# A change to a kernel

A Trainium2 kernel in raw Bass. Each change is traced through the code before it is run; then its result is given, and at the end why.

## The inputs

From the reference program:

~~~python
kernel_name = 'mk_sandwich_d1_jaxref_r8_e87f48'
~~~

The reference program's inputs, by name, type and shape:

~~~text
L0_attn_hidden_states: float32 [1, 2048, 256]
L0_attn_Wqkv_w: float32 [4096, 256]
L0_attn_Wqkv_b: float32 [4096]
L0_attn_lambda_q1: float32 [128]
L0_attn_lambda_k1: float32 [128]
L0_attn_lambda_q2: float32 [128]
L0_attn_lambda_k2: float32 [128]
L0_attn_subln_w: float32 [256]
L0_attn_out_w: float32 [256, 2048]
L0_attn_out_b: float32 [256]
L0_ffn_SU_ug: float32 [256]
L0_ffn_SU_dp: float32 [1024]
L0_ffn_Wscale_ug: float32 [2048]
L0_ffn_Wscale_dp: float32 [256]
L0_ffn_W_up: float32 [1024, 256]
L0_ffn_W_gate: float32 [1024, 256]
L0_ffn_W_down: float32 [256, 1024]
~~~

## The kernel

This version passes the check below. Parts that the changes do not touch are left out, as marked.

~~~python
import math
from collections import deque
from contextlib import ExitStack
from dataclasses import dataclass
import concourse.bass as bass
from concourse import mybir
F32 = mybir.dt.float32
F32R = mybir.dt.float32r
F16 = mybir.dt.float16
ALU = mybir.AluOpType
ACT = mybir.ActivationFunctionType
X = mybir.AxisListType.X
P = 128
SEQ = 2048
HID = 256
D = 128
NQH = 16
NKH = 8
GROUPS = NKH // 2
INTER = 1024
JT = INTER // 128
TILES = SEQ // P
CT = HID // P
LAMBDA_INIT = 0.8 - 0.6 * math.exp(-0.3 * 1)
SCALE = float(D) ** -0.5
EPS = 1e-5
BANK = 512
QB = BANK // P
DUOS = TILES
ALL_DUOS = GROUPS * DUOS
CHUNKS = 5
NS = 4
WORK_BANKS = 8 - NS
E1_ROOM = 10 * BANK
E2_ROOM = 7 * BANK
PT_ROOM = 6 * BANK
TURNS = 8
HALF_MAX = 32768.0
O_UNIT = 2048.0
MASKED = -1e30
LOWEST = -3e38
HIGHEST = 3e38
K_CHUNKS = SEQ // BANK
V_UNITS = TILES // 2
K_COL = NQH
SUBLN_COL = K_COL + NKH
WS_COL = SUBLN_COL + CT
SU_COL = WS_COL + 2 * JT
SUD_COL = SU_COL + CT
COLS = SUD_COL + JT
PAIR_ORDER = (3, 7, 4, 2, 5, 1, 6, 0)
LAST_ORDER = (0, 7, 1, 6, 2, 5, 3, 4)
FIRST_HALF = 3
QUERY_AT = 3
LATE_FIRST = False
GATED_EARLY = 8
FIRST_STEPS = (
# ... lines 58 to 66 left out
WITH_GATED = {
# ... lines 68 to 76 left out
AHEAD = {}
BY_VECTOR = ()
QUEUE_LAGS = {"Z": 1}
SCALAR_LAGS = {}
VECTOR_LAGS = {"Z": 1, "F": 1, "FH": 1, "U": 1}
FFN_CHUNKS = SEQ // BANK
Z_COLS = (0, 3 * BANK, BANK, 2 * BANK)
def chunk_tiles(c):
    return (2 * c, 2 * c + 1, TILES - 2 - 2 * c, TILES - 1 - 2 * c)
def pair_of(u):
    return (LAST_ORDER if u // (DUOS // 2) == GROUPS - 1 else PAIR_ORDER)[u % (DUOS // 2)]
def chunk_blocks(i):
    n = i + 1
    k = -(-n // QB)
    return [n // k + (c < n % k) for c in range(k)]
def first_key(i, c):
    return P * sum(chunk_blocks(i)[:c])
def duo_chunks(d):
    out = []
    e = 2 * pair_of(d // 2) + d % 2
    for n, (i, s) in enumerate(sorted(((TILES - 1 - e, 0), (e, 1)))):
        blocks = chunk_blocks(i)
        for c, b in enumerate(blocks):
            out.append((2 * d + n, s, i, c, b * P, c + 1 == len(blocks)))
    assert len(out) == CHUNKS
    return out
LAG = {"ACT": 0.17, "DVE": 0.14, "POOL": 0.1, "SP": 0.0}
SCORE_US, VALUE_US = 0.00136, 0.00257
@dataclass
class Op:
# ... lines 107 to 112 left out
    lag: float = 0.0
def ring(widths, room, restart=None):
    at, placed, live, blockers = 0, [], [], []
    for q, w in enumerate(widths):
        if q == restart:
            at = room // 2
        if at + w > room:
            at = 0
        blockers.append([x for x, a, b in live if a < at + w and at < b])
        live = [(x, a, b) for x, a, b in live if not (a < at + w and at < b)] + [(q, at, at + w)]
        placed.append(at)
        at += w
    return placed, blockers
def chunk_widths():
    return [c[4] for d in range(ALL_DUOS) for c in duo_chunks(d)]
def score_use(d, m, j):
    return CHUNKS * (2 * d + m) + j
def plan():
# ... lines 131 to 134 left out
    steps, orders, done = [], {e: [] for e in ("ACT", "DVE", "POOL", "SP")}, set()
# ... lines 136 to 141 left out
    def duo_of(q):
        return divmod(q, CHUNKS)
    def add(line, engine, kind, what, us, after, rank, lag=0.0):
        waiting.setdefault((engine, line), deque()).append(
            (count[0], Op(engine, kind, what, us, tuple(after), rank, lag)))
        count[0] += 1
    def spawn(kind, what):
# ... lines 149 to 170 left out
                        add("H", "ACT", "SPLIT", (d, jj), 0.19 + 0.00083 * ww, [("POOL", "MIX", (d, jj))], 2)
                        add("L", "DVE", "SPLIT", (d, jj), 0.13 + 0.00104 * ww, [("ACT", "SPLIT", (d, jj))], 2)
                        add("T", "SP", "SPLIT", (d, jj), 0.3 + 0.002 * ww, [("DVE", "SPLIT", (d, jj))] + room, 0, 2.2)
        elif kind == "PV":
            o, last = duo_chunks(what[0])[what[1]][0], duo_chunks(what[0])[what[1]][5]
            if last:
                add("P", "ACT", "SQ", o, 0.37, [pe] + ([("DVE", "VE", o - 4)] if o >= 4 else []), 0)
                add("N", "DVE", "VE", o, 0.13, [("ACT", "SQ", o)], 0)
                add("N", "POOL", "OT", o, 0.55, [("DVE", "VE", o)] + ([("DVE", "OL", o - 4)] if o >= 4 else []), 0)
                add("R", "ACT", "OH", o, 0.37, [("POOL", "OT", o)] + ([("SP", "OX", o - 4)] if o >= 4 else []), 0)
                add("R", "DVE", "OL", o, 0.4, [("ACT", "OH", o)], 0)
                add("X", "SP", "OX", o, 1.2, [("DVE", "OL", o)] + ([("PE", "OP", o - 4)] if o >= 4 else []), 0, 2.2)
        elif kind == "OP":
            add("Q", "DVE", "OP", what, 0.4, [pe], 1)
            if what % (2 * DUOS) >= 2 * DUOS - 2 and what // (2 * DUOS) + 1 < GROUPS:
                steps_of("WO", (what // (2 * DUOS) + 1, next(ch[1] for ch in duo_chunks(what // 2) if ch[0] == what)))
            tile = next(ch[2] for ch in duo_chunks(what // 2) if ch[0] == what)
            add("D", "SP", "OP", what, 0.1, [("DVE", "OP", what)], 1)
        elif kind == "QP":
            add("Q", "ACT", "QP", what, 0.37, [pe], 0)
# ... lines 191 to 212 left out
        elif kind in ("WQ", "WK", "WV"):
# ... lines 214 to 243 left out
                need = [("DVE", "OP", last_visit[chunk_tiles(c)[x]]) for x in (2 * half, 2 * half + 1)] if part == 0 \
# ... lines 245 to 283 left out
    def steps_of(kind, what):
        steps.append((kind, what))
        spawn(kind, what)
    def output_users(what):
        g, s = what
        if g == 0:
            return []
        return [o for o in range(2 * DUOS * g - 2, 2 * DUOS * g)
                if next(ch[1] for ch in duo_chunks(o // 2) if ch[0] == o) == s]
# ... lines 293 to 325 left out
                [x for c in range(2) for x in norm_steps(c, (0, 1, "add", 2, 3))]
# ... lines 327 to 365 left out
            return [("SP", "OX", what), ("DVE", "WO", (what // (2 * DUOS), tile_part(what)))]
# ... lines 367 to 385 left out
        if kind in ("G", "U"):
# ... lines 387 to 390 left out
        if kind in ("N", "DB") and what[0:1] == (2,) if kind == "N" else kind == "DB":
            return [("DVE", "OP", 2 * ALL_DUOS - 9)]
        return []
    def tile_part(o):
        return next(ch[1] for ch in duo_chunks(o // 2) if ch[0] == o)
    def pe_us(kind, what):
        if kind == "S":
            return SCORE_US * duo_chunks(what[0])[what[1 + 1]][4] + 0.01
        if kind == "PV":
            return VALUE_US * duo_chunks(what[0])[what[1]][4] + 0.02
        if kind == "IDLE":
            return 0.11 * what
        return {"OP": 0.66, "OV": 0.12, "QP": 0.71, "K": 1.41, "V": 1.42, "X": 0.44, "Z": 0.45, "F": 0.47, "G": 1.41,
                "U": 1.41, "CV": 0.12}.get(kind, 0.0)
    def bank_use(kind, what):
        return ("PV", duo_chunks(what[0])[what[1]][0]) if kind == "PV" else (kind, what)
    def may_start(kind, what):
        if any(x not in done for x in needs(kind, what)):
            return False
        use = bank_use(kind, what)
        if kind in evicted and use not in bank_of:
            last = min(latest, key=lambda x: x[0])[1]
            if last is not None and (*evicted[last[0]].split(), last[1]) not in done:
                return False
        return True
    def start_pe():
        for stream in (outputs, scores, norms, folds, products, gated) if LATE_FIRST else \
                (scores, outputs, norms, folds, products, gated):
            while stream and pe_us(*stream[0]) == 0.0 and may_start(*stream[0]):
                steps_of(*stream.popleft())
            if stream and may_start(*stream[0]) and pe_us(*stream[0]) > 0.0:
                kind, what = stream.popleft()
                use = bank_use(kind, what)
                if kind in evicted:
                    if use not in bank_of:
                        bank_of[use] = min(range(len(latest)), key=lambda b: latest[b][0])
                    held = kind == "PV" and not duo_chunks(what[0])[what[1]][5]
                    latest[bank_of[use]] = (10 ** 6 if held else len(steps), use)
                steps_of(kind, what)
                us = pe_us(kind, what)
                free_at["PE"] = now[0] + us
                busy["PE"] += us
                ending.append((now[0] + us + 0.12, count[0], ("PE", kind, what)))
                ending.append((now[0] + us, count[0] + 0.5, None))
                count[0] += 1
                return True
        return False
    def start(engine):
# ... lines 439 to 446 left out
        _, _, op = min(heads, key=lambda x: x[:2])
        line = next(line for (e, _), line in waiting.items() if e == engine and line and line[0][1] is op)
        line.popleft()
        orders[engine].append((op.kind, op.what))
# ... lines 451 to 475 left out
        done.update(name for at, _, name in ending if at <= now[0] + 1e-9 and name)
# ... lines 477 to 481 left out
def norm_steps(c, parts):
    return [("NA", (c, half)) if part == "add" else ("N", (c, part, half)) for part in parts for half in range(2)]
# ... lines 484 to 503 left out
def with_lags(steps, lags):
    placed = []
    for n, (kind, what) in enumerate(steps):
        lag = lags.get(kind, 0)
        placed.append((n + lag + (0.25 if lag else 0), (kind, what)))
    return [step for _, step in sorted(placed, key=lambda p: p[0])]
def placer(nc, first, end=229344):
    at = [first]
    def place(name, shape, dt=F32):
        size = 4
        for n in shape[1:]:
            size *= n
        made = nc.alloc_sbuf_tensor_at(name, shape, dt, offset=at[0])
        at[0] += -(-size // 32) * 32
        assert at[0] <= end, (name, at[0])
        return made
    place.at = lambda: at[0]
    return place
def build(nc, hidden, w_qkv, w_o, cols, rows, lams, w_ug, w_d, out):
    x_tiles = hidden[0].rearrange("(t p) c -> p t c", p=P)
    out_tiles = out[0].rearrange("(t p) c -> p t c", p=P)
    steps, orders, _, _ = plan()
# ... lines 526 to 531 left out
    with ExitStack() as whole:
        def semaphores(stack, *names):
            return [stack.enter_context(nc.semaphore(n)) for n in names]
        whole.enter_context(nc.allow_non_contiguous_dma(reason="short columns of biases and scales"))
        S = [whole.enter_context(nc.psum_tensor(f"score_bank{b}", [P, BANK], F32)) for b in range(NS)]
        T = [whole.enter_context(nc.psum_tensor(f"turn_bank{b}", [P, BANK], F32)) for b in range(2)]
        O = whole.enter_context(nc.psum_tensor("sum_bank", [P, BANK], F32))
        R = whole.enter_context(nc.psum_tensor("proj_bank", [P, BANK], F32))
# ... lines 540 to 547 left out
        with ExitStack() as att:
# ... lines 549 to 624 left out
            def raw_w(f):
                return w_raw[:, f % 2, :].rearrange("p (ct n) -> p ct n", ct=CT)
# ... lines 627 to 629 left out
            def wug(f, co):
                return ((k_hi[:, co, 3 * BANK:], k_lo[:, co, 3 * BANK:]),
                        (spare[:, 12 + co, :], spare[:, 14 + co, :]),
                        (wq_hi[:, co, :], wq_lo[:, co, :]),
                        (spare[:, 10 + co, :], w3_lo[:, co, :]))[f]
# ... lines 635 to 653 left out
            def in_halves(jt, c):
                return jt >= 6 or (c % 2 == 1 and jt < 2)
            def h_source(c, jt, ap):
                return ap.rearrange("p (a n) -> p a n", a=2) if in_halves(jt, c) else ap
            def h_tile(c, jt, lo, tt):
                ap = h_of(c, jt)[lo]
                if in_halves(jt, c):
                    return ap[:, tt // 2, tt % 2 * P:(tt % 2 + 1) * P]
                return ap[:, tt * P:(tt + 1) * P]
# ... lines 663 to 685 left out
            (rows_landed, lam_landed, cols_landed, w_landed, ident_base, ident_ready, mask_ready, stat_step,
             stats_ready, rstd_step, rstd_ready, xn_act, xn_dve, lam_dots, lam_exps, lam_step, lam_ready, b_ready, w_hi, w_lo,
             s_full, s_act, s_dve, t_full, t_hi, t_lo, r_full, r_hi, r_free, kv_full, kv_act, kv_dve, v_lo,
             neg_ready, sums_ready, ratio_step, ratio_ready, gain_ready, e2_scaled, e2_act, p_pool, p_hi, p_lo, pv_done, o_hi, o_lo,
             msq_ready, rms_step, rms_ready) = semaphores(
                att, "rows_landed", "lam_landed", "cols_landed", "w_landed", "ident_base", "ident_ready", "mask_ready",
                "stat_step", "stats_ready", "rstd_step", "rstd_ready", "xn_act", "xn_dve", "lam_dots", "lam_exps", "lam_step",
# ... lines 693 to 696 left out
            (had_step, had_ready, scales_ready, folded_ready, wt_hi_ready, wt_lo_ready, xr_landed, n_step, n_scaled, n_added, n_pool,
             y_rstd, z_rstd, z_ready, wsd_landed, wd_landed, wd_pool, wd_dve, g_full, u_full, g_act, h_ready,
             h_hi_ready, h_lo_ready, d_full, d_half_ready, d_sum_ready, d_stats, d_aggr, d_var, d_centred, d_rstd, d_final) = semaphores(
# ... lines 700 to 702 left out
                "d_sum_ready", "d_stats", "d_aggr", "d_var", "d_centred", "d_rstd", "d_final")
            ones_ready, sq_ready, bound_full, bound_read, bound_step, scale_ready, bv_ready, eps_step, eps_ready = semaphores(
                att, "ones_ready", "sq_ready", "bound_full", "bound_read", "bound_step", "scale_ready", "bv_ready",
                "eps_step", "eps_ready")
            oq_ready, o_full, o_read, o_step, so_ready = semaphores(
                att, "oq_ready", "o_full", "o_read", "o_step", "so_ready")
            turned_o = semaphores(att, *[f"turned_o{n}" for n in range(4)])
# ... lines 710 to 728 left out
                    tile = next(ch[2] for ch in duo_chunks(what // 2) if ch[0] == what)
                    first_visit[what] = tile not in seen
                    seen.add(tile)
                    last_visit[tile] = what
                    if first_visit[what]:
                        last_first_visit = what
            neg_use = {}
            for d in range(ALL_DUOS):
                for m in range(2):
                    for o, _, _, c, _, last in duo_chunks(d):
                        if last and c > 0:
                            neg_use[o, m] = len(neg_use)
            scaled_by_act = {x: n for n, x in enumerate([x for k, x in orders["ACT"] if k == "E2"])}
            scaled_by_pool = {x: n for n, x in enumerate([x for k, x in orders["POOL"] if k == "E2"])}
            WORK = (T[0], T[1], R, O)
# ... lines 744 to 756 left out
            def bank_for(*use):
                return WORK[bank_of[use]]
            def wait_turned(eng, q):
                eng.wait_ge(turned[q % TURNS], 16 * (q // TURNS + 1))
            def e1_of(q, w):
                return e1_all[:, e1_places[q]:e1_places[q] + w]
            def e2_of(q, w):
                return e2_all[:, e2_places[q]:e2_places[q] + w]
            def halves_of(q, w):
                at = 2 * e2_places[q]
                return p16[:, at:at + w], p16[:, at + w:at + 2 * w], p16[:, at:at + 2 * w]
            def tile_of(o):
                return next(ch[1:3] for ch in duo_chunks(o // 2) if ch[0] == o)
# ... lines 770 to 777 left out
            def q_cols(i):
                return (i % 2) * P
            def first_q_token(u, s):
                first = 2 * pair_of(u)
                return (TILES - 2 - first) * P if s == 0 else first * P
            block = att.enter_context(nc.Block())
            @block.sync
            def _(sp):
# ... lines 786 to 796 left out
                def load_input(c):
                    a, b = chunk_tiles(c)[0], chunk_tiles(c)[2]
                    sp.dma_start(z[:, 0:2, :], x_tiles[:, a:a + 2, :]).then_inc(xr_landed, 16)
                    sp.dma_start(z[:, 2:4, :], x_tiles[:, b:b + 2, :]).then_inc(xr_landed, 16)
                outputs_split = {g: 0 for g in range(GROUPS)}
                for kind, what in orders["SP"] + with_lags(tail, QUEUE_LAGS):
# ... lines 803 to 813 left out
                    elif kind == "OX":
                        o = what
                        sp.wait_ge(o_lo, o + 1)
                        if o >= 4:
                            sp.wait_ge(r_full, r_use["OP", o - 4] + 1)
                        sp.dma_start_transpose(oT16[:, o % 4, :].rearrange("p (b n) -> p b n", n=P), o16[:, o % 4, :])\
                          .then_inc(turned_o[o % 4], 16)
                    elif kind == "WV":
                        sp.wait_ge(w_lo, max(w_use[x, what] for x in ("WQ", "WK", "WV") if (x, what) in w_use) + 1)
                        if ("WQ", what) in w_use:
                            sp.wait_ge(w_lo, w_use["WQ", what] + 1)
                        sp.dma_start(w_raw[:, 0, :], w_o[what]).then_inc(w_landed, 16)
                    elif kind == "WO":
                        g = what[0]
                        outputs_split[g] += 1
                        if outputs_split[g] == 2:
                            sp.wait_ge(w_lo, max(w_use["WO", (g, s)] for s in range(2)) + 1)
                            if g + 1 < GROUPS:
                                sp.dma_start(w_raw[:, :, :], w_qkv[g + 1]).then_inc(w_landed, 16)
# ... lines 833 to 835 left out
                    elif kind == "OP" and what == last_first_visit:
                        sp.wait_ge(r_free, r_use["OP", last_first_visit] + 1)
                        sp.dma_start(wsd_row[:, :], rows[GROUPS + 1:GROUPS + 2, :].broadcast_to([P, HID]))\
                          .then_inc(wsd_landed, 16)
# ... lines 840 to 858 left out
            def _(pe):
                def free_bank(*use):
                    last = before[use]
                    if last and last[0] == "CV":
                        pe.wait_ge(bound_read, last[1] + 1)
                    elif last and last[0] == "OV":
                        pe.wait_ge(o_read, last[1] + 1)
                    elif last and last[0] in ("Z", "F", "X"):
                        pe.wait_ge(t_lo, t_use[last] + 1)
                    elif last and last[0] in ("QP", "OP"):
                        pe.wait_ge(r_free, r_use[last] + 1)
                    elif last and last[0] in ("K", "V"):
                        pe.wait_ge(kv_dve, kv_use[last] + 1)
                    elif last and last[0] == "DN":
                        pe.wait_ge(d_sum_ready, last[1] + 1)
                    elif last:
                        pe.wait_ge(o_lo, last[1] + 1)
                    return bank_for(*use)
                def score_bank(k):
                    if k >= NS:
                        pe.wait_ge(s_act, k - NS + 1)
                        pe.wait_ge(s_dve, k - NS + 1)
                    return S[k % NS]
                pe.wait_ge(ident_ready, 1)
                for kind, what in steps:
# ... lines 884 to 895 left out
                    elif kind == "S":
# ... lines 897 to 914 left out
                        if d % 2 == 0:
                            pe.wait_ge(r_free, r_use["QP", (d // 2, s, m)] + 1)
                        pe.matmul(bank[:, 0:w], ql, kh, start=False, stop=True).then_inc(s_full, 1)
                    elif kind == "CV":
                        pe.wait_ge(sq_ready, 2 * what + 1)
# ... lines 920 to 924 left out
                    elif kind == "PV":
# ... lines 926 to 932 left out
                        for b in range(w // P):
# ... lines 934 to 938 left out
                            mm = pe.matmul(bank[:, 0:HID], lo, v16[:, kt, 0, :], start=False, stop=(kt == i))
                        mm.then_inc(pv_done, 1)
                    elif kind == "K":
                        g, m, c = what
# ... lines 943 to 1066 left out
            def _(act):
                def exponential(d, m, j):
# ... lines 1069 to 1075 left out
                    if m == 0 and e1_blockers[q]:
                        act.wait_ge(p_lo, max(e1_blockers[q]) + 1)
                    if m == 1:
                        for x in e2_blockers[q]:
                            wait_turned(act, x)
                    e = e1_of(q, w) if m == 0 else e2_of(q, w)
                    act.activation(e, S[k % NS][:, 0:w], ACT.Exp, bias=negmx[:, d % 2, m, s:s + 1],
                                   scale=-1.0 if alone else 1.0, accum_out=ssum[:, d % 4, s, m, c:c + 1]).then_inc(s_act, 1)
                act.dma_start(x_in[:, 2:4, :], x_tiles[:, 2:4, :]).then_inc(x_landed[0], 16)
                act.dma_start(x_in[:, 6:8, :], x_tiles[:, 6:8, :]).then_inc(x_landed[1], 16)
                act.dma_start(w_raw[:, :, 0:BANK], w_qkv[0][:, :, 0:BANK]).then_inc(w_landed, 16)
                act.dma_start(x_in[:, 12:16, :], x_tiles[:, 12:16, :]).then_inc(x_landed[3], 16)
                for kind, what in orders["ACT"] + with_lags(tail, SCALAR_LAGS):
                    if kind == "E":
                        exponential(*what)
                    elif kind == "E2":
# ... lines 1092 to 1094 left out
                        act.wait_ge(ratio_ready, o + 1)
                        act.activation(e, e, ACT.Copy, scale=ratio[:, d % 4, s:s + 1]).then_inc(e2_act, 1)
                    elif kind == "SPLIT":
                        d, j = what
                        o, s, _, _, w, _ = duo_chunks(d)[j]
                        q = CHUNKS * d + j
                        act.wait_ge(gain_ready, o + 1)
                        act.wait_ge(p_pool, q + 1)
                        act.activation(halves_of(q, w)[0], e1_of(q, w), ACT.Copy,
                                       scale=gain[:, d % 4, s:s + 1]).then_inc(p_hi, 1)
                    elif kind == "SQ":
                        o = what
                        act.wait_ge(pv_done, max(CHUNKS * (o // 2) + j for j, ch in enumerate(duo_chunks(o // 2))
                                                 if ch[0] == o) + 1)
                        if o >= 4:
                            act.wait_ge(rms_step, o - 3)
                        act.activation(o_half[:, o % 2, :], bank_for("PV", o)[:, 0:HID], ACT.Square,
                                       scale=float(2 * D) ** -0.5 / O_UNIT, accum_out=msq[:, o % 4:o % 4 + 1])\
                           .then_inc(msq_ready, 1)
                    elif kind == "OH":
                        o = what
                        act.wait_ge(rms_ready, o + 1)
                        if o >= 4:
                            act.wait_ge(turned_o[o % 4], 16 * (o // 4))
                        act.activation(o16[:, o % 4, 0:HID], bank_for("PV", o)[:, 0:HID], ACT.Copy,
                                       scale=rms[:, o % 4:o % 4 + 1]).then_inc(o_hi, 1)
                    elif kind == "OQ":
                        act.wait_ge(w_landed, 16 * (2 * what + 2))
                        if what == 0:
                            act.wait_ge(b_ready, 2)
                        for n in range(2 * CT):
                            if n >= 2:
# ... lines 1127 to 1130 left out
                    elif kind == "QP":
                        u, s, m = what
                        act.wait_ge(r_full, r_use[kind, what] + 1)
                        if u == 0:
                            act.wait_ge(b_ready, 2)
# ... lines 1136 to 1152 left out
                    elif kind == "NX":
                        act.wait_ge(rstd_ready, what + 1)
                        for t in range(4 * what, 4 * what + 2):
                            act.activation(x_in[:, t, :], x_in[:, t, :], ACT.Identity, bias=shift[:, t:t + 1],
                                           scale=rstd[:, t:t + 1]).then_inc(xn_act, 1)
                    elif kind == "X":
                        q, ct = divmod(what, CT)
# ... lines 1160 to 1162 left out
                    elif kind == "WQ":
                        act.wait_ge(w_landed, 16 * (2 * what + 1))
                        if what > 0:
                            act.wait_ge(r_full, r_use["QP", (DUOS // 2 * what - 1, 1, 1)] + 1)
                        act.activation(wq_hi[:, :, :], w_raw[:, :, 0:BANK], ACT.Copy, scale=SCALE).then_inc(w_hi, 1)
                    elif kind == "WK":
                        if what == 0:
# ... lines 1170 to 1174 left out
                    elif kind == "WV":
                        act.wait_ge(scale_ready, what + 1)
                        act.activation(wkv_hi[:, :, HID:2 * HID], w_raw[:, :, BANK + HID:2 * BANK], ACT.Copy,
                                       scale=v_scale[:, what:what + 1]).then_inc(w_hi, 1)
                    elif kind == "WO":
                        g, s = what
                        act.wait_ge(so_ready, g + 1)
                        if g > 0:
                            act.wait_ge(r_full, max(r_use["OP", o] for o in range(2 * DUOS * g - 2, 2 * DUOS * g)
                                                    if tile_of(o)[0] == s) + 1)
                        for et in range(CT):
# ... lines 1186 to 1276 left out
            def _(dve):
                def d_product(n):
                    return d_sum[:, n % 2, :] if n < TILES - 1 else bank_for("DN", n)[:, 0:HID]
                def finish(n):
                    x, tile = n % 2, chunk_tiles(n // QB)[n % QB]
                    dve.wait_ge(d_centred, n + 1)
                    dve.wait_ge(d_rstd, n + 1)
                    if n >= 4:
                        dve.wait_ge(stored[n % 4], 16 * (n // 4))
                    dve.scalar_tensor_tensor(out=d_out[:, n % 4, 0:HID], in0=d_sum[:, x, :], scalar=d_rs[:, x:x + 1],
                                             in1=acc[:, tile, :], op0=ALU.mult, op1=ALU.add).then_inc(d_final, 1)
                for kind, what in orders["DVE"] + with_lags(tail, VECTOR_LAGS):
                    if kind == "S":
# ... lines 1290 to 1308 left out
                        if last and c > 0:
                            dve.wait_ge(s_dve, k + 1)
                            dve.tensor_reduce(negmx[:, d % 2, m, s:s + 1], mx[:, d % 2, m, s, 0:c + 1], X,
                                              ALU.max, negate=True).then_inc(neg_ready, 1)
                    elif kind == "SPLIT":
                        d, j = what
# ... lines 1315 to 1342 left out
                                                 scalar=float(HID), in1=b_sq[:, what:what + 1],
                                                 op0=ALU.mult, op1=ALU.add).then_inc(bound_read, 1)
                    elif kind == "OL":
                        o = what
                        dve.wait_ge(o_hi, o + 1)
                        dve.scalar_tensor_tensor(out=o16[:, o % 4, HID:2 * HID], in0=bank_for("PV", o)[:, 0:HID],
                                                 scalar=rms[:, o % 4:o % 4 + 1], in1=o16[:, o % 4, 0:HID],
                                                 op0=ALU.mult, op1=ALU.subtract).then_inc(o_lo, 1)
                    elif kind == "OS":
                        dve.wait_ge(o_full, what + 1)
                        if what > 0:
                            dve.wait_ge(so_ready, what)
                        dve.tensor_reduce(o_bound[:, 0:1], bank_for("OV", what)[:, 0:4], X, ALU.add).then_inc(o_read, 1)
                    elif kind == "QP":
                        u, s, m = what
                        dve.wait_ge(r_hi, n_qp[what] + 1)
                        head = u // (DUOS // 2) * 4 + 2 * s + m
                        dve.scalar_tensor_tensor(out=q_lo[:, u % 2, s, m, :], in0=bank_for(kind, what)[:, 0:HID],
                                                 scalar=bq[:, head:head + 1],
                                                 in1=q_hi[:, u % 2, s, m, :].bitcast(F32),
                                                 op0=ALU.add, op1=ALU.subtract).then_inc(r_free, 1)
                    elif kind == "K":
                        g, m, c = what
# ... lines 1366 to 1389 left out
                                          v16[:, 2 * v:2 * v + 2, 0, :], ALU.subtract)\
                           .then_inc(v_lo, 1)
                    elif kind == "OP":
                        o, u = what, r_use[kind, what]
                        _, i = tile_of(o)
                        dve.wait_ge(r_full, u + 1)
                        if o % (2 * DUOS) == 0:
                            dve.wait_ge(so_ready, o // (2 * DUOS) + 1)
                        dve.wait_ge(r_free, u)
                        so_far = out_b_row[:, :] if first_visit[o] else acc[:, i, :]
                        dve.scalar_tensor_tensor(out=acc[:, i, :], in0=bank_for(kind, o)[:, 0:HID],
                                                 scalar=out_unit[:, o // (2 * DUOS):o // (2 * DUOS) + 1], in1=so_far,
                                                 op0=ALU.mult, op1=ALU.add).then_inc(r_free, 1)
                    elif kind == "LN":
                        dve.wait_ge(x_landed[what], 32 if what < 2 else 16)
                        for t in range(4 * what, 4 * what + 4):
                            dve.bn_stats(stats[:, t, :], x_in[:, t, :]).then_inc(stat_step, 1)
                        dve.wait_ge(stat_step, 4 * what + 4)
# ... lines 1408 to 1420 left out
                    elif kind == "WQ":
# ... lines 1422 to 1425 left out
                        if what == 0:
                            dve.wait_ge(cols_landed, 16)
                            dve.tensor_scalar(bq[:, :], col[:, 0:NQH], SCALE, None, ALU.mult).then_inc(b_ready, 1)
                            dve.tensor_scalar(subln_s[:, :], col[:, SUBLN_COL:SUBLN_COL + CT], 1.0 - LAMBDA_INIT,
                                              None, ALU.mult).then_inc(b_ready, 1)
                    elif kind == "WK":
                        dve.wait_ge(w_hi, w_use[kind, what] + 1)
# ... lines 1433 to 1457 left out
                    elif kind == "LAM2":
# ... lines 1459 to 1465 left out
                        dve.scalar_tensor_tensor(out=lam_abs[:, 0:1], in0=neg_lam[:, :], scalar=-1.0, in1=neg_lam[:, :],
                                                 op0=ALU.mult, op1=ALU.max).then_inc(lam_step, 1)
                        dve.wait_ge(lam_step, 3)
                        dve.tensor_scalar(lam_abs[:, 1:2], lam_abs[:, 0:1], 1.0, None, ALU.add).then_inc(lam_step, 1)
# ... lines 1470 to 1506 left out
                    elif kind == "N" and what[1] % 2 == 0:
# ... lines 1508 to 1510 left out
                        if part == 0:
                            dve.wait_ge(r_free, max(r_use["OP", last_visit[t]] for _, t in pair) + 1)
                            if c > 0:
                                dve.wait_ge(z_rstd, c)
# ... lines 1515 to 1540 left out
                    elif kind == "DN":
# ... lines 1542 to 1554 left out
                        dve.wait_ge(d_aggr, what + 1)
                        dve.tensor_scalar(d_ve[:, x:x + 1], d_mv[:, x, 1:2], EPS, None, ALU.add).then_inc(d_var, 1)
                        dve.tensor_scalar(d_sum[:, x, :], d_product(what), d_mv[:, x, 0:1], None,
                                          ALU.subtract).then_inc(d_centred, 1)
                        if what >= 1:
                            finish(what - 1)
                    elif kind == "DEND":
                        finish(TILES - 1)
                    elif kind == "VE":
                        o = what
                        c, g = slice(o % 4, o % 4 + 1), o // (2 * DUOS)
                        dve.wait_ge(msq_ready, o + 1)
                        if o % (2 * DUOS) == 0:
                            dve.wait_ge(eps_ready, g + 1)
                        if o >= 4:
                            dve.wait_ge(rms_ready, o - 3)
                        dve.tensor_scalar(rms_b[:, c], msq[:, c], eps_v[:, g:g + 1], None, ALU.add).then_inc(rms_step, 1)
                    elif kind == "SUMS":
                        o = what
                        d, chunks = o // 2, [ch for ch in duo_chunks(o // 2) if ch[0] == o]
                        s, nch = chunks[0][1], len(chunks)
                        last_j = max(j for j, ch in enumerate(duo_chunks(d)) if ch[0] == o)
                        dve.wait_ge(s_act, s_use(d, 1, last_j) + 1)
# ... lines 1578 to 1587 left out
            def _(pool):
                def mix(d, j):
                    o, s, _, _, w, _ = duo_chunks(d)[j]
                    q = CHUNKS * d + j
                    a, b = e1_of(q, w), e2_of(q, w)
                    if (d, j) in scaled_by_act:
                        pool.wait_ge(e2_act, scaled_by_act[d, j] + 1)
                    else:
                        pool.wait_ge(e2_scaled, scaled_by_pool[d, j] + 1)
                    pool.tensor_tensor(a, a, b, ALU.add).then_inc(p_pool, 1)
                def norm(o):
                    c = slice(o % 4, o % 4 + 1)
                    pool.wait_ge(rms_step, o + 1)
                    if o >= 4:
                        pool.wait_ge(o_lo, o - 3)
                    pool.tensor_tensor(rms[:, c], rms_b[:, c], half_neg[:, 0:1], ALU.pow)\
                        .then_inc(rms_ready, 1)
                def floor(g):
                    c = slice(g, g + 1)
                    pool.tensor_scalar(bound[:, 2:3], v_scale[:, c], full[:, 1:2], 0.0, ALU.mult, ALU.add)\
                        .then_inc(eps_step, 1)
                    pool.wait_ge(eps_step, g + 1)
                    pool.tensor_tensor(eps_v[:, c], bound[:, 2:3], bound[:, 2:3], ALU.mult).then_inc(eps_ready, 1)
                pool.memset(ident[:, :], 0.0).then_inc(ident_base, 1)
                pool.memset(mask[:, :], 0.0).then_inc(ident_base, 1)
# ... lines 1613 to 1620 left out
                for kind, what in orders["POOL"] + tail:
# ... lines 1622 to 1650 left out
                            .then_inc(v_lo, 1)
                    elif kind == "OS":
                        g = slice(what, what + 1)
                        pool.wait_ge(o_read, what + 1)
                        pool.tensor_scalar(o_bound[:, 1:2], o_bound[:, 0:1], 1.0, 1e-24, ALU.mult, ALU.add)\
                            .then_inc(o_step, 1)
                        pool.wait_ge(o_step, 4 * what + 1)
                        pool.tensor_tensor(o_bound[:, 2:3], o_bound[:, 1:2], half_neg[:, 0:1], ALU.pow)\
                            .then_inc(o_step, 1)
                        pool.wait_ge(o_step, 4 * what + 2)
                        pool.tensor_scalar(o_scale[:, g], o_bound[:, 2:3], HALF_MAX, 0.0, ALU.mult, ALU.add)\
                            .then_inc(o_step, 1)
                        pool.tensor_scalar(out_unit[:, g], o_bound[:, 1:2], o_bound[:, 2:3], 1.0 / (HALF_MAX * O_UNIT),
                                           ALU.mult, ALU.mult).then_inc(o_step, 1)
                        pool.wait_ge(o_step, 4 * what + 4)
                        pool.tensor_scalar(subln_o[:, what, :], subln_s[:, :], o_scale[:, g], 0.0, ALU.mult, ALU.add)\
                            .then_inc(so_ready, 1)
                    elif kind == "CS":
                        pool.wait_ge(bound_read, what + 1)
                        if what > 0:
                            pool.wait_ge(scale_ready, what)
# ... lines 1672 to 1681 left out
                        if what > 0:
                            pool.wait_ge(eps_ready, what)
                            floor(what)
                    elif kind == "LAM":
# ... lines 1686 to 1777 left out
_INS = ['hidden', 'w_qkv', 'w_o', 'cols', 'rows', 'lams', 'w_ug', 'w_d']
# ... lines 1779 to 1800 left out
def kernel(**inputs):
# ... lines 1802 to 1808 left out
    for name in _INS:
        a = _np.ascontiguousarray(laid[name])
        arrays[f"in_{name}_dram"] = a
        args.append(nc.dram_tensor(f"in_{name}_dram", a.shape, _mybir.dt.from_np(a.dtype), kind="ExternalInput").ap())
    out = nc.dram_tensor("out_0_dram", (1, SEQ, HID), _mybir.dt.float32, kind="ExternalOutput").ap()
# ... lines 1814 to 1817 left out
~~~

## The check

Each version is built for the chip and then run in the instruction-level simulator with its race detector on. The run must end, and the outputs must be finite and agree with the reference within bounds. A version can fail by a data race, a semaphore race, a deadlock, NaN or inf, wrong values, a read of memory that it has not written, or a refusal by the build. The simulator fills memory that was never written with NaN and refuses most reads of bytes that still belong to an earlier tile. The race detector takes semaphore waits and drains, with what follows from them, as order. Queue order serves between TensorE's matmuls and transposes, except in the row-tile case below; on another engine it does not order a compute instruction's write after an earlier compute instruction's read, whatever the distance. It also counts as data races, when nothing orders them, two engines on one PSUM bank and 32-partition quadrant, reads included; two matmuls from different row tiles of one tiling mode into one bank and quadrant; and two Pool instructions in which different Q7 cores both read or both write the same 16 partitions, the cores being counted from each operand's start partition. A wait on an engine's compute instruction covers its earlier compute instructions. Most reads of SBUF or PSUM bytes last written under another tensor's name are refused, padding included.

## Change 1, to the kernel above

~~~diff
--- before.py
+++ after.py
@@ -37,6 +37,7 @@
 TURNS = 8
 HALF_MAX = 32768.0
 O_UNIT = 2048.0
+O_SHRINK = 2.0 ** -15
 MASKED = -1e30
 LOWEST = -3e38
 HIGHEST = 3e38
@@ -174,14 +175,14 @@
         elif kind == "PV":
             o, last = duo_chunks(what[0])[what[1]][0], duo_chunks(what[0])[what[1]][5]
             if last:
-                add("P", "ACT", "SQ", o, 0.37, [pe] + ([("DVE", "VE", o - 4)] if o >= 4 else []), 0)
-                add("N", "DVE", "VE", o, 0.13, [("ACT", "SQ", o)], 0)
-                add("N", "POOL", "OT", o, 0.55, [("DVE", "VE", o)] + ([("DVE", "OL", o - 4)] if o >= 4 else []), 0)
-                add("R", "ACT", "OH", o, 0.37, [("POOL", "OT", o)] + ([("SP", "OX", o - 4)] if o >= 4 else []), 0)
+                add("P", "ACT", "OH", o, 0.28, [pe] + ([("SP", "OX", o - 4)] if o >= 4 else []), 0)
+                add("P", "ACT", "SQ", o, 0.37, [pe] + ([("POOL", "OT", o - 4)] if o >= 4 else []), 0)
+                scaled = [("POOL", "OS", o // (2 * DUOS))] if o % (2 * DUOS) == 0 else []
+                add("N", "POOL", "OT", o, 0.85, [("ACT", "SQ", o)] + scaled + ([("DVE", "OP", o - 4)] if o >= 4 else []), 1)
                 add("R", "DVE", "OL", o, 0.4, [("ACT", "OH", o)], 0)
                 add("X", "SP", "OX", o, 1.2, [("DVE", "OL", o)] + ([("PE", "OP", o - 4)] if o >= 4 else []), 0, 2.2)
         elif kind == "OP":
-            add("Q", "DVE", "OP", what, 0.4, [pe], 1)
+            add("Q", "DVE", "OP", what, 0.4, [pe, ("POOL", "OT", what)], 1)
             if what % (2 * DUOS) >= 2 * DUOS - 2 and what // (2 * DUOS) + 1 < GROUPS:
                 steps_of("WO", (what // (2 * DUOS) + 1, next(ch[1] for ch in duo_chunks(what // 2) if ch[0] == what)))
             tile = next(ch[2] for ch in duo_chunks(what // 2) if ch[0] == what)
@@ -411,6 +412,8 @@
         if kind in evicted and use not in bank_of:
             last = min(latest, key=lambda x: x[0])[1]
             if last is not None and (*evicted[last[0]].split(), last[1]) not in done:
+                return False
+            if last is not None and last[0] == "PV" and ("ACT", "SQ", last[1]) not in done:
                 return False
         return True
     def start_pe():
@@ -732,6 +735,7 @@
                     last_visit[tile] = what
                     if first_visit[what]:
                         last_first_visit = what
+            last_part = {ch[0]: CHUNKS * d + j for d in range(ALL_DUOS) for j, ch in enumerate(duo_chunks(d))}
             neg_use = {}
             for d in range(ALL_DUOS):
                 for m in range(2):
@@ -873,6 +877,7 @@
                         pe.wait_ge(d_sum_ready, last[1] + 1)
                     elif last:
                         pe.wait_ge(o_lo, last[1] + 1)
+                        pe.wait_ge(msq_ready, last[1] + 1)
                     return bank_for(*use)
                 def score_bank(k):
                     if k >= NS:
@@ -1104,20 +1109,19 @@
                                        scale=gain[:, d % 4, s:s + 1]).then_inc(p_hi, 1)
                     elif kind == "SQ":
                         o = what
-                        act.wait_ge(pv_done, max(CHUNKS * (o // 2) + j for j, ch in enumerate(duo_chunks(o // 2))
-                                                 if ch[0] == o) + 1)
+                        act.wait_ge(pv_done, last_part[o] + 1)
                         if o >= 4:
-                            act.wait_ge(rms_step, o - 3)
+                            act.wait_ge(rms_ready, o - 3)
                         act.activation(o_half[:, o % 2, :], bank_for("PV", o)[:, 0:HID], ACT.Square,
                                        scale=float(2 * D) ** -0.5 / O_UNIT, accum_out=msq[:, o % 4:o % 4 + 1])\
                            .then_inc(msq_ready, 1)
                     elif kind == "OH":
                         o = what
-                        act.wait_ge(rms_ready, o + 1)
+                        act.wait_ge(pv_done, last_part[o] + 1)
                         if o >= 4:
                             act.wait_ge(turned_o[o % 4], 16 * (o // 4))
                         act.activation(o16[:, o % 4, 0:HID], bank_for("PV", o)[:, 0:HID], ACT.Copy,
-                                       scale=rms[:, o % 4:o % 4 + 1]).then_inc(o_hi, 1)
+                                       scale=O_SHRINK).then_inc(o_hi, 1)
                     elif kind == "OQ":
                         act.wait_ge(w_landed, 16 * (2 * what + 2))
                         if what == 0:
@@ -1346,7 +1350,7 @@
                         o = what
                         dve.wait_ge(o_hi, o + 1)
                         dve.scalar_tensor_tensor(out=o16[:, o % 4, HID:2 * HID], in0=bank_for("PV", o)[:, 0:HID],
-                                                 scalar=rms[:, o % 4:o % 4 + 1], in1=o16[:, o % 4, 0:HID],
+                                                 scalar=O_SHRINK, in1=o16[:, o % 4, 0:HID],
                                                  op0=ALU.mult, op1=ALU.subtract).then_inc(o_lo, 1)
                     elif kind == "OS":
                         dve.wait_ge(o_full, what + 1)
@@ -1393,12 +1397,11 @@
                         o, u = what, r_use[kind, what]
                         _, i = tile_of(o)
                         dve.wait_ge(r_full, u + 1)
-                        if o % (2 * DUOS) == 0:
-                            dve.wait_ge(so_ready, o // (2 * DUOS) + 1)
+                        dve.wait_ge(rms_ready, o + 1)
                         dve.wait_ge(r_free, u)
                         so_far = out_b_row[:, :] if first_visit[o] else acc[:, i, :]
                         dve.scalar_tensor_tensor(out=acc[:, i, :], in0=bank_for(kind, o)[:, 0:HID],
-                                                 scalar=out_unit[:, o // (2 * DUOS):o // (2 * DUOS) + 1], in1=so_far,
+                                                 scalar=rms[:, o % 4:o % 4 + 1], in1=so_far,
                                                  op0=ALU.mult, op1=ALU.add).then_inc(r_free, 1)
                     elif kind == "LN":
                         dve.wait_ge(x_landed[what], 32 if what < 2 else 16)
@@ -1560,15 +1563,6 @@
                             finish(what - 1)
                     elif kind == "DEND":
                         finish(TILES - 1)
-                    elif kind == "VE":
-                        o = what
-                        c, g = slice(o % 4, o % 4 + 1), o // (2 * DUOS)
-                        dve.wait_ge(msq_ready, o + 1)
-                        if o % (2 * DUOS) == 0:
-                            dve.wait_ge(eps_ready, g + 1)
-                        if o >= 4:
-                            dve.wait_ge(rms_ready, o - 3)
-                        dve.tensor_scalar(rms_b[:, c], msq[:, c], eps_v[:, g:g + 1], None, ALU.add).then_inc(rms_step, 1)
                     elif kind == "SUMS":
                         o = what
                         d, chunks = o // 2, [ch for ch in duo_chunks(o // 2) if ch[0] == o]
@@ -1596,10 +1590,16 @@
                         pool.wait_ge(e2_scaled, scaled_by_pool[d, j] + 1)
                     pool.tensor_tensor(a, a, b, ALU.add).then_inc(p_pool, 1)
                 def norm(o):
-                    c = slice(o % 4, o % 4 + 1)
+                    c, g = slice(o % 4, o % 4 + 1), o // (2 * DUOS)
+                    pool.wait_ge(msq_ready, o + 1)
+                    if o % (2 * DUOS) == 0:
+                        pool.wait_ge(eps_ready, g + 1)
+                        pool.wait_ge(o_step, 5 * g + 5)
+                    if o >= 4:
+                        pool.wait_ge(r_free, r_use["OP", o - 4] + 1)
+                    pool.tensor_scalar(rms_b[:, c], msq[:, c], eps_v[:, g:g + 1], out_unit[:, g:g + 1], ALU.add, ALU.mult)\
+                        .then_inc(rms_step, 1)
                     pool.wait_ge(rms_step, o + 1)
-                    if o >= 4:
-                        pool.wait_ge(o_lo, o - 3)
                     pool.tensor_tensor(rms[:, c], rms_b[:, c], half_neg[:, 0:1], ALU.pow)\
                         .then_inc(rms_ready, 1)
                 def floor(g):
@@ -1654,15 +1654,16 @@
                         pool.wait_ge(o_read, what + 1)
                         pool.tensor_scalar(o_bound[:, 1:2], o_bound[:, 0:1], 1.0, 1e-24, ALU.mult, ALU.add)\
                             .then_inc(o_step, 1)
-                        pool.wait_ge(o_step, 4 * what + 1)
+                        pool.wait_ge(o_step, 5 * what + 1)
                         pool.tensor_tensor(o_bound[:, 2:3], o_bound[:, 1:2], half_neg[:, 0:1], ALU.pow)\
                             .then_inc(o_step, 1)
-                        pool.wait_ge(o_step, 4 * what + 2)
+                        pool.wait_ge(o_step, 5 * what + 2)
                         pool.tensor_scalar(o_scale[:, g], o_bound[:, 2:3], HALF_MAX, 0.0, ALU.mult, ALU.add)\
                             .then_inc(o_step, 1)
-                        pool.tensor_scalar(out_unit[:, g], o_bound[:, 1:2], o_bound[:, 2:3], 1.0 / (HALF_MAX * O_UNIT),
-                                           ALU.mult, ALU.mult).then_inc(o_step, 1)
-                        pool.wait_ge(o_step, 4 * what + 4)
+                        pool.tensor_scalar(o_bound[:, 1:2], o_bound[:, 2:3], HALF_MAX * O_UNIT * O_SHRINK, 0.0,
+                                           ALU.mult, ALU.add).then_inc(o_step, 1)
+                        pool.wait_ge(o_step, 5 * what + 4)
+                        pool.tensor_tensor(out_unit[:, g], o_bound[:, 1:2], o_bound[:, 1:2], ALU.mult).then_inc(o_step, 1)
                         pool.tensor_scalar(subln_o[:, what, :], subln_s[:, :], o_scale[:, g], 0.0, ALU.mult, ALU.add)\
                             .then_inc(so_ready, 1)
                     elif kind == "CS":
~~~

### Trace

1. The hunks in order:
 - `O_SHRINK = 2.0 ** -15` is added.
 - Plan: ACT now runs "OH" then "SQ" on line "P"; "VE" is gone from DVE. "OT" on POOL follows SQ, OS for the group and OP o-4. "OL" still follows only OH. DVE "OP" also follows OT.
 - `may_start`: a bank last used by PV also needs ("ACT", "SQ").
 - `last_part` holds the last chunk index per output.
 - `free_bank`: PV also waits `msq_ready`.
 - ACT SQ: `rms_step` becomes `rms_ready`. ACT OH: waits `pv_done`, scale is a constant.
 - DVE OL: constant scalar. DVE OP: waits `rms_ready`, scalar is `rms`; its `so_ready` wait goes.
 - DVE VE is removed, with its waits on `msq_ready`, `eps_ready` and `rms_ready`.
 - Pool `norm` computes `rms_b` and `rms`.
 - Pool OS: five `o_step` increments instead of four; `out_unit` is squared.

2. Is the algebra right? Let B be `o_bound[:, 1:2]` first. `o_scale` = HALF_MAX·B^-0.5. The second `o_bound[:, 1:2]` is B^-0.5·2^15·2^11·2^-15 = 2048·B^-0.5. `out_unit` is its square. `rms` = ((msq+eps)·out_unit)^-0.5 = (O_UNIT/rms(O)) / (o_scale·O_UNIT·O_SHRINK) = 1/(rms(O)·o_scale·O_SHRINK). The projection carries O·O_SHRINK·w·o_scale, so the product is O·w/rms(O). The old form gave the same. The scaling closes.

3. Do the `o_step` counts match? For what=0: values 1, 2, then o_scale and o_bound give 4, and out_unit gives 5. Waits are 1, 2, 4, and `norm(0)` waits 5·0+5 = 5. For what=3: first wait 16, then 17, 19, and norm(96) waits 20. The rewrite of `o_bound[:, 1:2]` follows the pow that reads it, closed by the wait for 5·what+2. The next group's first write to that column follows the `out_unit` read: DVE OS waits `so_ready` >= what, whose increment comes after `out_unit` on Pool, and Pool then waits `o_read`. Each count is reached by a fixed set of increments.

4. Are the `rms` slots safe? `rms_b[:, o%4]` at o=4 is rewritten after pow(0) reads it. Norm(4) waits `r_free` for OP 0, and DVE OP 0 waited `rms_ready` >= 1, which covers pow(0). The same `r_free` wait covers OP 0's read of `rms[:, 0:1]` before pow(4) writes it. For o=127 it waits on OP 123. Inside `norm`, `rms_step` >= o+1 orders the pow after the `rms_b` write.

5. Is `msq` safe? SQ 4 waits `rms_ready` >= 1, so pow(0), and before it the Pool tensor_scalar that read `msq[:, 0:1]`, is done. Pool reads `msq` only after `msq_ready` >= o+1. The operands `msq`, `eps_v` and `out_unit` are sliced by partition columns as on DVE before, and no PSUM operand reaches Pool.

6. Does Pool wait on its own later work? `eps_ready` >= g+1 is raised by `floor(g)` on Pool. For g>0 that sits in CS g, whose `v_scale` feeds the V split that PV needs, so it is planned before OT 32g. The place of `floor(0)` is left out. `o_step` 5g+5 comes from Pool OS g, and the plan now lists ("POOL", "OS", g) before OT 32g. OT o needs OP o-4, which needs OT o-4: the chain goes downward and has no cycle in the printed lines.

7. Are the `o16` slots safe? OH 4 waits `turned_o[0]` >= 16, so the transpose of output 0 has landed. OL 4 waits `o_hi` >= 5 and so inherits that. OX waits `o_lo`, and OP on PE still guards `oT16`. The constant scale is an immediate on both engines.

8. The PV bank has three readers per output. Which orders hold between them?
 - OH: `act.wait_ge(pv_done, last_part[o] + 1)`, reads `bank_for("PV", o)[:, 0:HID]`, raises `o_hi`.
 - SQ: the same `pv_done` wait, then `rms_ready` for o >= 4; reads the same bank on ACT, raises `msq_ready`.
 - OL: `dve.wait_ge(o_hi, o + 1)`; reads the same bank on DVE, raises `o_lo`.

 In the old text SQ raised `msq_ready`, VE waited on it and raised `rms_step`, Pool waited and raised `rms_ready`, OH waited on that, and OL followed OH. SQ was therefore finished before OL began. The new text has OH before SQ on ACT, since both are added to line "P" in that order.

9. Is SQ o ordered against OL o by anything else? For o=0: `last_part[0]` is a chunk of duo 0. OH 0 finishes and `o_hi` = 1. DVE may start OL 0 at once, while ACT goes on to SQ 0, with no `rms_ready` wait for o < 4. Both read 128 partitions × 256 fp32 columns of one bank. `o_hi` covers OH and what precedes it on ACT, not the SQ behind it. SQ never waits `o_lo`. A middle output, o=64: SQ waits `rms_ready` >= 61, about norm(60), and says nothing of OL 64. The last, o=127: SQ waits `rms_ready` >= 124, again nothing of OL 127.

10. Could a neighbouring DVE wait close it? A DVE SPLIT placed before OL o might wait a `p_hi` raised after SQ o on ACT. The plan makes OL ready as soon as ACT OH is done, with rank 0, so such an instruction would have to fall between for all 128 outputs. Nothing in the plan makes OL follow SQ. The two new `msq_ready` waits stand in PE's `free_bank` and Pool's `norm`; neither is on DVE ahead of OL. The suspicion stays open.

11. Does a pair of reads matter? The Trainium skill's PSUM page says that two engines on one bank and 32-partition quadrant at once collide, ScalarE read with VectorE read included, and that software must guard it by semaphore. The check counts exactly this as a data race.

12. Bank reuse by PE is guarded on both sides: `o_lo` and `msq_ready` of the last PV user. no number It is a minor matter beside step 9.

13. Weighing: algebra, counts, slot reuse and plan order close as far as printed. The bank shared by SQ on ACT and OL on DVE has no order from the first output on. A data race on a PSUM bank is the forecast, ahead of any remote chance of a hang in unprinted planning lines.

Verdict before the run: it fails with a data race (chance of passing: 4 in 100).

### Result

The version failed with a data race.

~~~text
PsumBankConflict: PSUM bank conflict (core 0): DVE READ(sum_bank) and the earlier Activation READ(sum_bank) both use PSUM bank 6, partitions 0-31, and nothing orders them: the earlier instruction is Activation instruction #83 and engine DVE is only synchronized with Activation instructions through #82.
Prior Instruction I-13251 : ACT Activation wait:S[pv_done]>=2 out=[dt.float32@o_half_82_set:[[512, 128], [1, 256]], dt.float32@few_88_set:[[56, 128], [1, 1]]] in=[dt.float32@sum_bank_set:[[512, 128], [1, 256]], 0, 0.000030517578125, 0] func=ActivationFunctionType.Square  update:S[msq_ready]++1
Current Instruction I-18184 : DVE TensorScalarPtr wait:S[o_hi]>=1 out=[dt.float16@o16_64_set+256:[[2048, 128], [1, 256]]] in=[dt.float32@sum_bank_set:[[512, 128], [1, 256]], 0.000030517578125, dt.float16@o16_64_set:[[2048, 128], [1, 256]]] op0=AluOpType.mult reverse0=False op1=AluOpType.subtract reverse1=False apply_transpose=False is_tensor_scalar_addr=False is_scalar_tensor_tensor=True is_tensor_tensor_scan=False negate_second_output=False  update:S[o_lo]++1
~~~

## Trying a fix

Steps 8 and 9 found this fault. The Activation read is the Square of SQ 0, #83, raising `msq_ready`; the DVE read is OL 0, whose `o_hi` >= 1 covers only #82, OH 0. OL needs `msq_ready` >= o + 1, planned after SQ. Step 12's `o_half` rewrite also needs a wait.

~~~diff
--- before.py
+++ after.py
@@ -180,5 +180,5 @@
                 scaled = [("POOL", "OS", o // (2 * DUOS))] if o % (2 * DUOS) == 0 else []
                 add("N", "POOL", "OT", o, 0.85, [("ACT", "SQ", o)] + scaled + ([("DVE", "OP", o - 4)] if o >= 4 else []), 1)
-                add("R", "DVE", "OL", o, 0.4, [("ACT", "OH", o)], 0)
+                add("R", "DVE", "OL", o, 0.4, [("ACT", "OH", o), ("ACT", "SQ", o)], 0)
                 add("X", "SP", "OX", o, 1.2, [("DVE", "OL", o)] + ([("PE", "OP", o - 4)] if o >= 4 else []), 0, 2.2)
         elif kind == "OP":
@@ -1113,4 +1113,6 @@
                         if o >= 4:
                             act.wait_ge(rms_ready, o - 3)
+                        if o >= 2:
+                            act.wait_ge(msq_ready, o - 1)
                         act.activation(o_half[:, o % 2, :], bank_for("PV", o)[:, 0:HID], ACT.Square,
                                        scale=float(2 * D) ** -0.5 / O_UNIT, accum_out=msq[:, o % 4:o % 4 + 1])\
@@ -1350,4 +1352,5 @@
                         o = what
                         dve.wait_ge(o_hi, o + 1)
+                        dve.wait_ge(msq_ready, o + 1)
                         dve.scalar_tensor_tensor(out=o16[:, o % 4, HID:2 * HID], in0=bank_for("PV", o)[:, 0:HID],
                                                  scalar=O_SHRINK, in1=o16[:, o % 4, 0:HID],
~~~

OL o now starts only after both ACT reads of its bank, and the plan lists it after SQ o, so the wait should be met. SQ o waits on SQ o-2, already ahead of it on ACT, before rewriting the same `o_half` slot. The new dependency shifts the plan, and left-out planning lines could hide a cycle or a wait that the old order supplied. The fp16 range under `O_SHRINK` is a smaller risk. Chance of passing: 75 in 100.

The patched version passed the check.

The run confirms the order between SQ and OL; the patched version was not run on a chip. The patch cures the fault and keeps OH first, giving up the overlap of OL with SQ. Planning SQ before OH would also let `o_hi` cover both reads. That the `o_half` rewrite "also needs a wait" is not proven, as no run tested that hunk alone. The `msq_ready` wait in `free_bank` is now redundant, since `o_lo` implies SQ.

## Why change 1 failed

The rule comes from the check and the message: two engines on one PSUM bank and 32-partition quadrant need an order, even when both only read. In the passing kernel the chain `msq_ready`, `rms_step`, `rms_ready`, `o_hi` put SQ before OL.

A chip would likely be harmed too (not run): the Trainium skill's PSUM page measures ScalarE read against VectorE read on one bank and quadrant as PSUM_COLLISION, mostly with wrong data.

The trace in hindsight. Steps 8 and 9 decided it. Step 10 rightly found nothing in the plan that makes OL follow SQ. The `o_step` counts of step 3, the `rms` slots of step 4 and the Pool chain of step 6 are unchanged in the patched version and pass. Step 6 rested on left-out lines for `floor(0)` and for the place of CS in the plan. Step 12's `o_half` doubt stays partly open: the patched version orders the rewrite with a wait of its own, and no run shows whether the check would have asked for it.

To carry over. When two reads of one PSUM bank on an engine swap places, check which of them the other engine's semaphore wait still covers. A read issued after the increment is not covered by that wait. Unless another wait orders the two reads, one way or the other, they can fall at the same time, and two engines' reads of one bank and quadrant then collide.
